# A change to a kernel

A Trainium2 kernel in Tile for eight cores. Each change is traced through the code before it is run; then its result is given, and at the end why.

## The inputs

From the reference program:

~~~python
kernel_name = 'mk_seq_postln_d2_jaxref_r8_a2d4ea'
~~~

The reference program's inputs, by name, type and shape, before any split over the cores:

~~~text
L0_attn_x: bfloat16 [8, 256, 256]
L0_attn_W_in: bfloat16 [1024, 256]
L0_attn_conv_w: bfloat16 [512, 1, 4]
L0_attn_conv_b: bfloat16 [512]
L0_attn_W_out: bfloat16 [256, 512]
L0_attn_W_mlp1: bfloat16 [1024, 256]
L0_attn_W_mlp2: bfloat16 [256, 1024]
L0_ffn_gate_w: bfloat16 [32, 256]
L0_ffn_Wg: bfloat16 [32, 256, 96]
L0_ffn_Wu: bfloat16 [32, 256, 96]
L0_ffn_Wd: bfloat16 [32, 96, 256]
L0_ffn_cWg: bfloat16 [16, 256, 128]
L0_ffn_cWu: bfloat16 [16, 256, 128]
L0_ffn_cWd: bfloat16 [16, 128, 256]
L1_attn_Wq: bfloat16 [256, 2048]
L1_attn_bq: bfloat16 [2048]
L1_attn_Wk: bfloat16 [256, 512]
L1_attn_bk: bfloat16 [512]
L1_attn_Wv: bfloat16 [256, 512]
L1_attn_bv: bfloat16 [512]
L1_attn_Wo: bfloat16 [2048, 256]
L1_attn_bo: bfloat16 [256]
L1_ffn_gate_weight: bfloat16 [16, 256]
L1_ffn_gate_up_weights: bfloat16 [16, 352, 256]
L1_ffn_down_weights: bfloat16 [16, 256, 176]
L1_ffn_shared_gate_up: bfloat16 [704, 256]
L1_ffn_shared_down: bfloat16 [256, 352]
~~~

## The kernel

This version passes the check below. Parts that the changes do not touch are left out, as marked.

~~~python
import contextlib
import concourse.bass as bass
import concourse.tile as tile
from concourse import mybir
F32 = mybir.dt.float32
F16 = mybir.dt.float16
BF16 = mybir.dt.bfloat16
ACT = mybir.ActivationFunctionType
ALU = mybir.AluOpType
AX = mybir.AxisListType
ENG = mybir.EngineType
PSUM = bass.MemoryType.PSUM
CHIP = [list(range(8))]
HALF = (slice(0, 128), slice(128, 256))
def input_shard_spec():
    ax = ("core_a", "core_b", "hbm")
    return {
        "L0_attn_x": (ax, None, None),
        "L0_ffn_Wg": (ax, None, None),
        "L0_ffn_Wu": (ax, None, None),
        "L0_ffn_cWg": (ax, None, None),
        "L0_ffn_cWu": (ax, None, None),
        "L1_ffn_gate_up_weights": (ax, None, None),
        "L1_ffn_down_weights": (None, ax, None),
        "L1_ffn_shared_down": (ax, None),
    }
class _K:
    def __init__(self, tc, ins, outs):
        self.tc, self.nc, self.ins, self.outs = tc, tc.nc, ins, outs
    def run(self):
        tc = self.tc
        with contextlib.ExitStack() as st:
            self.const = st.enter_context(tc.tile_pool(name="const", bufs=1))
            self.wt = st.enter_context(tc.tile_pool(name="wt", bufs=1))
            self.act = st.enter_context(tc.tile_pool(name="act", bufs=1))
            self.tmp = st.enter_context(tc.tile_pool(name="tmp", bufs=2))
            self.dram = st.enter_context(tc.tile_pool(name="dram", bufs=1, space=bass.MemoryType.DRAM))
            self.pmm = st.enter_context(tc.tile_pool(name="pmm", bufs=4, space=PSUM))
            self.pacc = st.enter_context(tc.tile_pool(name="pacc", bufs=2, space=PSUM))
            self.ptr = st.enter_context(tc.tile_pool(name="ptr", bufs=2, space=PSUM))
# ... lines 41 to 46 left out
    def mm4(self, name="mm"):
        return self.pmm.tile([128, 2, 256], F32, tag="mm", name=name)
    def mm(self, out, lhsT, rhs, start, stop):
        self.nc.tensor.matmul(out, lhsT, rhs, start=start, stop=stop)
    def loads(self):
        nc, ins, const, wt, act = self.nc, self.ins, self.const, self.wt, self.act
        nc.scalar.preload_act_table(ACT.Silu)
        x2 = const.tile([128, 2, 256], BF16, name="x")
        nc.sync.dma_start(out=x2[:], in_=ins["L0_attn_x"][0].rearrange("(t p) d -> p t d", t=2))
        self.x = [x2[:, t, :] for t in range(2)]
        wa = wt.tile([128, 7168], BF16, tag="wa", name="wa")
# ... lines 58 to 67 left out
        self.idh = const.tile([128, 128], F16, name="idh")
        self.idb = const.tile([128, 128], BF16, name="idb")
        self.id2 = const.tile([128, 2, 128], F16, name="id2")
        self.mhalf = const.tile([128, 2], F32, name="mhalf")
        rows = const.tile([32, 128], BF16, name="rows")
        cw16 = const.tile([128, 4, 4], BF16, name="cw16")
        g0 = const.tile([32, 256], BF16, name="g0")
        g1 = const.tile([16, 256], BF16, name="g1")
        self.bo = const.tile([128, 256], BF16, name="bo")
        nc.vector.memset(rows[:], 0.0)
        nc.vector.memset(self.mhalf[:], -0.5)
        for t in (self.idb, self.idh):
            nc.vector.memset(t[:], 1.0)
            nc.gpsimd.affine_select(out=t[:], in_=t[:], pattern=[[-1, 128]], compare_op=ALU.is_equal,
                                    fill=0.0, base=0, channel_multiplier=1)
        for t in range(2):
            nc.gpsimd.tensor_copy(self.id2[:, t, :], self.idh[:])
        nc.scalar.dma_start(out=cw16[:], in_=ins["L0_attn_conv_w"].rearrange("(j p) o c -> p j (o c)", p=128))
        nc.gpsimd.dma_start(out=rows[0:4, :], in_=ins["L0_attn_conv_b"].rearrange("(j p) -> j p", p=128))
        nc.scalar.dma_start(out=rows[20:24, :], in_=ins["L1_attn_bk"].rearrange("(j p) -> j p", p=128))
        nc.scalar.dma_start(out=rows[24:28, :], in_=ins["L1_attn_bv"].rearrange("(j p) -> j p", p=128))
        nc.scalar.dma_start(out=rows[4:20, :], in_=ins["L1_attn_bq"].rearrange("(j p) -> j p", p=128))
        stg = act.tile([128, 10240], BF16, tag="cwb", name="stg")
        rawB = stg[:, 0:1536].rearrange("p (a c) -> p a c", a=4)
        self.mineB = [act.tile([128, n, 4, 128], BF16, name=f"mineB{q}") for q, n in enumerate((1, 2, 2))]
        for gu, nw in enumerate(("L0_ffn_Wg", "L0_ffn_Wu")):
# ... lines 94 to 96 left out
        for gu, ns in enumerate(("L0_ffn_cWg", "L0_ffn_cWu")):
            for c in range(2):
                nc.sync.dma_start(out=self.mineB[2][:, c, gu * 2:gu * 2 + 2, :],
                                  in_=ins[ns][c].rearrange("(k p) i -> p k i", k=2))
        self.wd = wt.tile([128, 24, 256], BF16, name="wd")
        nc.sync.dma_start(out=self.wd[:], in_=ins["L0_ffn_Wd"].rearrange("e i h -> (e i) h").rearrange("(j p) h -> p j h", p=128))
        self.rawB, self.small = rawB, (rows, cw16, g0, g1)
    def loads_d(self):
        nc, ins, wt, act = self.nc, self.ins, self.wt, self.act
        raw = wt.tile([128, 7168], BF16, tag="wa", name="rawD")
        self.rawD = raw[:, 0:1536].rearrange("p (c h) -> p c h", c=6)
        self.rawS = raw[:, 1536:3072].rearrange("p (c h) -> p c h", c=6)
        for dst, src in ((self.rawD, ins["L1_ffn_gate_up_weights"].rearrange("e r h -> (e r) h")),
                         (self.rawS, ins["L1_ffn_shared_gate_up"])):
            nc.sync.dma_start(out=dst[:, 0:5, :], in_=src[0:640, :].rearrange("(c p) h -> p c h", p=128))
            nc.sync.dma_start(out=dst[0:64, 5, :], in_=src[640:704, :])
        dn = self.dn = raw[0:32, 3072:6272]
        dsrc = ins["L1_ffn_down_weights"].rearrange("e h i -> h e i")
        nc.vector.memset(dn[:, 3168:3200], 0.0)
        nc.sync.dma_start(out=dn[:, 0:2048].rearrange("h (e i) -> h e i", e=16), in_=dsrc[:, :, 0:128])
        nc.sync.dma_start(out=dn[:, 2048:2816].rearrange("h (e i) -> h e i", e=16), in_=dsrc[:, :, 128:176])
        nc.sync.dma_start(out=dn[:, 2816:3168], in_=ins["L1_ffn_shared_down"][:, :])
    def prep_d(self):
        nc, act = self.nc, self.act
        self.mineD = act.tile([128, 2, 2, 2, 128], BF16, name="mineD")
        self.mineDr = act.tile([128, 2, 2, 2, 48], BF16, name="mineDr")
        self.mineWd = act.tile([128, 25, 32], BF16, name="mineWd")
        sh = act.tile([128, 2, 2, 384], BF16, name="shT")
        self.shT = [sh[:, g] for g in range(2)]
        nc.vector.memset(sh[:, :, :, 352:384], 0.0)
        def bank():
            return self.ptr.tile([128, 1024], BF16, tag="trp", name="trp")
        for k in range(2):
            for raw, first in ((self.rawD, True), (self.rawS, False)):
                ps = bank()
                for c in range(6):
                    n = 128 if c < 5 else 64
                    nc.tensor.transpose(ps[:, c * 128:c * 128 + n], raw[0:n, c, k * 128:(k + 1) * 128], self.idb[0:n, 0:n])
                if first:
                    v = ps[:, 0:704].rearrange("p (e g i) -> p e g i", e=2, g=2)
                    nc.scalar.copy(self.mineD[:, :, k, :, :], v[:, :, :, 0:128])
                    nc.scalar.copy(self.mineDr[:, k].rearrange("p g e i -> p e g i"), v[:, :, :, 128:176])
                else:
                    nc.scalar.copy(sh[:, :, k, 0:352], ps[:, 0:704].rearrange("p (g i) -> p g i", g=2))
        ps = bank()
        for j in range(25):
            nc.tensor.transpose(ps[:, j * 32:(j + 1) * 32], self.dn[:, j * 128:(j + 1) * 128], self.idb[0:32, 0:32])
        nc.scalar.copy(self.mineWd[:].rearrange("p j h -> p (j h)"), ps[:, 0:800])
    def smalls(self):
        nc, const = self.nc, self.const
        rows, cw16, g0, g1 = self.small
        self.conv_w = const.tile([128, 4, 4], F32, name="conv_w")
        nc.vector.tensor_copy(self.conv_w[:], cw16[:])
        self.diag = [(self.act, self.wt)[b].tile([128, 2, 4, 128], BF16, tag=("mineD", "wk")[b], name=f"diag{b}") for b in range(2)]
        for i in (2, 3, 0, 1):
            for c in range(4):
                if i >= 2:
                    nc.gpsimd.tensor_scalar(self.diag[i // 2][:, i % 2, c, :], self.idb[:], self.conv_w[:, i, c:c + 1], None, op0=ALU.mult)
                else:
                    nc.scalar.activation(self.diag[i // 2][:, i % 2, c, :], self.idb[:], ACT.Copy, scale=self.conv_w[:, i, c:c + 1])
    def smalls1(self):
        nc, const = self.nc, self.const
        rows, cw16, g0, g1 = self.small
        ps = self.ptr.tile([128, 1024], BF16, tag="trp", name="trp")
        nc.tensor.transpose(ps[:, 0:32], rows[:], self.idb[0:32, 0:32])
        self.vecs = const.tile([128, 32], F32, name="vecs")
        nc.vector.tensor_copy(self.vecs[:], ps[:, 0:32])
    def smalls2(self):
        nc, const, ins = self.nc, self.const, self.ins
        rows, cw16, g0, g1 = self.small
        self.gw0 = const.tile([128, 2, 32], BF16, name="gw0")
        self.gw1 = const.tile([128, 2, 16], BF16, name="gw1")
        ps = self.ptr.tile([128, 1024], BF16, tag="trp", name="trp")
# ... lines 170 to 172 left out
        nc.scalar.copy(self.gw0[:].rearrange("p k e -> p (k e)"), ps[:, 0:64])
        nc.scalar.copy(self.gw1[:].rearrange("p k e -> p (k e)"), ps[:, 64:96])
        self.qscale = float(1.0 / (128.0 ** 0.5))
        self.bqs = const.tile([128, 16], F32, name="bqs")
        nc.vector.tensor_scalar(self.bqs[:], self.vecs[:, 4:20], self.qscale, None, op0=ALU.mult)
    def gather_b(self):
        nc, tc, wt = self.nc, self.tc, self.wt
        for n, q in ((0, 0), (1, 1), (1, 2)):
            nc.gpsimd.tensor_copy(self.mineB[n][:, q - n], self.rawB[:, :, q * 128:(q + 1) * 128])
        self.Bt = [wt.tile([128, 8, n, 4, 128], BF16, tag=f"b{q}", name=f"B{q}") for q, n in enumerate((1, 2, 2))]
        self.send(self.Bt, self.mineB, ["p n a i -> p (n a i)"] * 3, ["p r n a i -> p r (n a i)"] * 3, ["R p f -> S p R f"] * 3)
    def gather_d(self):
        wt = self.wt
        self.D = wt.tile([128, 8, 2, 4, 128], BF16, tag="b1", name="D")
        self.Dr = wt.tile([128, 4, 8, 96], BF16, tag="b0", name="Dr")
        self.wdT = wt.tile([128, 8, 800], BF16, tag="wa", name="wdT")
        self.send([self.D, self.Dr, self.wdT], [self.mineD, self.mineDr, self.mineWd],
                  ["p e k g i -> p (e k g i)", "p k g e i -> p (k g) (e i)", "p j h -> p (j h)"],
                  ["p r e a i -> p r (e a i)", "p a r i -> p a r i", "p r f -> p r f"],
                  ["R p f -> S p R f", "R p a i -> S p a R i", "R p f -> S p R f"])
    def send(self, dst, src, spat, dpat, pats):
        with self.tc.collective(replica_groups=CHIP, shared_outs=[d[:] for d in dst], sems=len(dst)) as cc:
            incs = [cc.remote_dma_broadcast_einops(d[:].rearrange(dp), s[:].rearrange(sp), remote_sem=sem, repeat=p)
                    for sem, d, s, sp, dp, p in zip(cc.sems, dst, src, spat, dpat, pats)]
            for sem, inc, d in zip(cc.sems, incs, dst):
                cc.wait_inc(sem, inc, acquire=[d[:]])
    def loads_b2(self):
        nc, ins, wt = self.nc, self.ins, self.wt
        self.cwd = wt.tile([128, 16, 256], BF16, name="cwd")
        nc.gpsimd.memset(self.cwd[:, 0, 0:2], 0.0)
        nc.sync.dma_start(out=self.cwd[:], in_=ins["L0_ffn_cWd"].rearrange("e p h -> p e h"))
    def loads_c(self):
        nc, ins, wt = self.nc, self.ins, self.wt
        self.wk = wt.tile([128, 2, 512], BF16, name="wk")
        self.wv = wt.tile([128, 2, 512], BF16, name="wv")
        self.wq = wt.tile([128, 2, 2048], BF16, name="wq")
        self.wo = wt.tile([128, 16, 256], BF16, name="wo")
        for w, nm in ((self.wk, "Wk"), (self.wv, "Wv"), (self.wq, "Wq")):
            nc.sync.dma_start(out=w[:], in_=ins["L1_attn_" + nm].rearrange("(p k) c -> p k c", k=2))
        nc.sync.dma_start(out=self.wo[:], in_=ins["L1_attn_Wo"].rearrange("(h p) c -> p h c", p=128))
    def trans(self, src16, dst, t, inter=False, eng=None):
        nc = self.nc
        ps = self.ptr.tile([128, 2, 128], F16, tag="trp", name="trh")
        for k in range(2):
            s = src16.rearrange("t (p k) -> t k p", k=2)[:, k, :] if inter else src16[:, k * 128:(k + 1) * 128]
            nc.tensor.transpose(ps[:, k, :], s, self.idh[:])
        if eng is nc.scalar:
            nc.scalar.copy(dst[:, :, HALF[t]], ps[:])
        else:
            nc.vector.tensor_copy(dst[:, :, HALF[t]], ps[:])
    def norm_sum(self, ps, resid, scale=None):
        nc, tmp = self.nc, self.tmp
        x2 = tmp.tile([128, 256], F32, name="x2")
        if scale is None:
            nc.vector.tensor_tensor(x2[:], ps, resid[:], op=ALU.add)
        else:
            nc.vector.scalar_tensor_tensor(x2[:], ps, scale, resid[:], op0=ALU.mult, op1=ALU.add)
        st = tmp.tile([128, 6], F32, name="bnst")
        nc.vector.bn_stats(st[:], x2[:])
        mv = tmp.tile([128, 2], F32, name="bnmv")
        nc.vector.bn_aggr(mv[:], st[:])
        r = tmp.tile([128, 1], F32, name="rs_r")
        v = tmp.tile([128, 1], F32, name="rs_v")
        nc.vector.tensor_scalar(v[:], mv[:, 1:2], 1e-5, None, op0=ALU.add)
        nc.gpsimd.tensor_tensor(r[:], v[:], self.mhalf[:, 0:1], op=ALU.pow)
        return x2, mv, r
    def norm_hi(self, s, out):
        x2, mv, r = s
        self.nc.vector.tensor_scalar(out, x2[:], mv[:, 0:1], r[:], op0=ALU.subtract, op1=ALU.mult)
    def norm_full(self, s, out):
        x2, mv, r = s
        nmr = self.tmp.tile([128, 1], F32, name="nmr")
        self.nc.vector.tensor_scalar(nmr[:], mv[:, 0:1], r[:], -1.0, op0=ALU.mult, op1=ALU.mult)
        self.nc.scalar.activation(out, x2[:], ACT.Identity, scale=r[:], bias=nmr[:])
    def stage_a(self):
        nc, act, tmp = self.nc, self.act, self.tmp
        hT = [act.tile([128, 2, 256], F16, tag=f"a{16 + i}", name=f"hT{i}") for i in range(2)]
        ss = tmp.tile([128, 2], F32, name="ss")
        sq0, sq1 = (tmp.tile([128, 256], F32, tag="x2", name="sq") for _ in range(2))
        nc.vector.scalar_tensor_tensor(sq0[:], self.x[0], 1.0, self.x[0], op0=ALU.mult, op1=ALU.mult, accum_out=ss[:, 0:1])
        nc.scalar.activation(sq1[:], self.x[1], ACT.Square, accum_out=ss[:, 1:2])
        v = tmp.tile([128, 2], F32, name="rx_v")
        nc.vector.tensor_scalar(v[:], ss[:], 1e-24, 1.0 / 256, op0=ALU.max, op1=ALU.mult)
        rx = tmp.tile([128, 2], F32, name="rx")
        nc.gpsimd.tensor_tensor(rx[:], v[:], self.mhalf[:], op=ALU.pow)
        hi = [tmp.tile([128, 256], F16, name="h_hi") for t in range(2)]
        lo = [tmp.tile([128, 256], F16, name="h_lo") for t in range(2)]
        for t in range(2):
            nc.vector.tensor_scalar(hi[t][:], self.x[t], rx[:, t:t + 1], None, op0=ALU.mult)
        for t in range(2):
            nc.vector.scalar_tensor_tensor(lo[t][:], self.x[t], rx[:, t:t + 1], hi[t][:], op0=ALU.mult, op1=ALU.subtract)
        for t in range(2):
            self.trans(hi[t][:], hT[0], t, eng=nc.scalar)
        for t in range(2):
            self.trans(lo[t][:], hT[1], t)
        self.smalls()
        rows, cw16, g0, g1 = self.small
        ins = self.ins
        def proj(dst, e0):
            for p in range(2):
                for k in range(2):
                    self.mm(dst, self.w_in[:, k, e0:e0 + 128], hT[p][:, k, :], p + k == 0, p + k == 2)
        xp = {}
        xh = self.wt.tile([128, 2, 4, 260], F16, tag="wq", name="xh")
        nc.gpsimd.memset(xh[:, :, :, 0:4], 0.0)
        def split(b):
            for j in (2 * b, 2 * b + 1):
                nc.scalar.copy(xh[:, 0, j, 4:260], xp[b][:, j % 2, :])
                nc.vector.tensor_tensor(xh[:, 1, j, 4:260], xp[b][:, j % 2, :], xh[:, 0, j, 4:260], op=ALU.subtract)
        def conv(b):
            cv = self.mm4("cv")
            for j in (2 * b, 2 * b + 1):
                n = 0
                for p in range(2):
                    for c in range(4):
                        self.mm(cv[:, j % 2, :], self.diag[j // 2][:, j % 2, c, :], xh[:, p, j, c + 1:c + 257], n == 0, n == 7)
                        n += 1
            return cv
        szx = self.wt.tile([128, 2, 4, 256], F32, tag="wo", name="szx")
        sz, sx = szx[:, 0], szx[:, 1]
        yf = [act.tile([128, 256], F32, tag=f"oT{j}", name=f"yf{j}") for j in range(4)]
        ys = [act.tile([128, 2, 256], F16, tag=f"oT{4 + j}", name=f"ys{j}") for j in range(4)]
# ... lines 295 to 325 left out
        h2T = act.tile([128, 2, 256], F16, tag="xBT", name="h2T")
        po = [self.pacc.tile([128, 256], F32, tag="acc_ps", name="po") for _ in range(2)]
        for t in range(2):
            n = 0
            for j in (2, 3, 0, 1):
                for y in range(2):
                    self.mm(po[t][:], ys[j][:, y, HALF[t]], self.w_out[:, j, :], n == 0, n == 7)
                    n += 1
        x1 = [act.tile([128, 256], F32, tag=f"xB{t}", name=f"x1_{t}") for t in range(2)]
        xx1 = [act.tile([128, 256], F32, tag=f"V{t}", name=f"xx1_{t}") for t in range(2)]
        h2 = [tmp.tile([128, 256], F16, tag="h_hi", name="h2") for t in range(2)]
        for t in range(2):
            nc.vector.tensor_tensor(h2[t][:], po[t][:], self.x[t], op=ALU.add)
            nc.vector.tensor_tensor(x1[t][:], po[t][:], self.x[t], op=ALU.add)
            self.trans(h2[t][:], h2T, t)
        ss2 = tmp.tile([128, 2], F32, name="ss2")
        for t in range(2):
            nc.gpsimd.tensor_tensor(xx1[t][:], x1[t][:], self.x[t], op=ALU.add)
            sq = tmp.tile([128, 256], F32, tag="x2", name="sq")
            nc.scalar.activation(sq[:], x1[t][:], ACT.Square, accum_out=ss2[:, t:t + 1])
        rl = [(act, self.wt)[t].tile([128, 8, 128], F16, tag=("kT", "wv")[t], name=f"rl{t}") for t in range(2)]
        for t in range(2):
            for b in range(2):
                ps = self.pmm.tile([128, 4, 128], F32, tag="mm", name="m1")
# ... lines 350 to 357 left out
        v2 = tmp.tile([128, 2], F32, name="rx_v")
        nc.vector.tensor_scalar(v2[:], ss2[:], 1e-24, 1.0 / 256, op0=ALU.max, op1=ALU.mult)
        r2 = tmp.tile([128, 2], F32, name="rx")
        nc.gpsimd.tensor_tensor(r2[:], v2[:], self.mhalf[:], op=ALU.pow)
        self.smalls2()
        self.xA = [act.tile([128, 256], F32, name=f"xA{t}") for t in range(2)]
        self.xAT, self.xATl = (act.tile([128, 2, 256], F16, name=n) for n in ("xAT", "xATl"))
        pm = []
        for t in range(2):
            pm.append(self.pacc.tile([128, 256], F32, tag="acc_ps", name="pm"))
            for j in range(8):
                self.mm(pm[t][:], rl[t][:, j, :], self.w_m2[:, j, :], j == 0, j == 7)
        S, hi = [], []
        for t in range(2):
            S.append(self.norm_sum(pm[t][:], xx1[t], r2[:, t:t + 1]))
            hi.append(tmp.tile([128, 256], F16, tag="h_lo", name="sp_hi"))
        self.lo = [tmp.tile([128, 256], F16, name=f"sp_lo{t}") for t in range(2)]
        for t in range(2):
            self.norm_hi(S[t], hi[t][:])
            self.trans(hi[t][:], self.xAT, t)
        for t in range(2):
            self.norm_full(S[t], self.xA[t][:])
            nc.gpsimd.tensor_tensor(self.lo[t][:], self.xA[t][:], hi[t][:], op=ALU.subtract)
    def route_logits(self, srcs, gw, E):
        lg = self.ptr.tile([128, 2, 32], F32, tag="trp", name="lg")
        for t in range(2):
            n = 0
            for src in srcs:
                for k in range(2):
                    self.mm(lg[:, t, 0:E], src[:, k, HALF[t]], gw[:, k, :], n == 0, n == 2 * len(srcs) - 1)
                    n += 1
        return lg
    def route_1(self, lg, E):
        nc, tmp = self.nc, self.tmp
        m8 = tmp.tile([128, 2, 8], F32, name="m8")
        nb = tmp.tile([128, 2], F32, name="nb")
# ... lines 394 to 396 left out
        th = tmp.tile([128, 2, E], F32, name="th")
# ... lines 398 to 400 left out
    def route_2(self, lg, m8, th, E, renorm):
        nc, tmp = self.nc, self.tmp
        den = tmp.tile([128, 2, E], F32, name="den")
        nc.vector.tensor_scalar(den[:], th[:], -1.0, 1.0, op0=ALU.mult, op1=ALU.add)
        nc.vector.reciprocal(den[:], den[:])
        ex = tmp.tile([128, 2, E], F32, name="ex")
        mk = tmp.tile([128, 2, E], F32, name="mk")
        sm = tmp.tile([128, 2], F32, name="sm")
# ... lines 409 to 415 left out
        rs = tmp.tile([128, 2], F32, name="rsum")
        nc.vector.reciprocal(rs[:], sm[:])
        return mk, rs
    def route_t(self, cwh, n, dst):
        nc = self.nc
        ps = self.ptr.tile([48, 256], F16, tag="trp", name="cwp")
        for t in range(2):
            nc.tensor.transpose(ps[0:n, HALF[t]], cwh[:, t, 0:n], self.idh[:])
        nc.vector.tensor_copy(dst, ps[0:n, :])
    def gu_alloc(self, jj):
        g, u = self.mm4("g"), self.mm4("u")
        return g, u
    def gu_mm(self, jj, w, gu, col, xT, ts):
        for i, dst in enumerate(gu):
            for q in range(w):
                for k in range(2):
                    self.mm(dst[:, q, ts], col(jj * 2 + q, i, k), xT[:, k, ts], k == 0, k == 1)
    def gu_act(self, jj, w, gu, name):
        nc = self.nc
        sg = self.tmp.tile([128, 2, 256], F16, tag="PT", name="sg", bufs=3)
        nc.scalar.activation(sg[:, 0:w], gu[0][:, 0:w], ACT.Silu)
        at = self.act.tile([128, 2, 256], F16, tag=f"a{jj}", name=f"{name}{jj}")
        nc.vector.tensor_tensor(at[:, 0:w], sg[:, 0:w], gu[1][:, 0:w], op=ALU.mult)
        return at
    def ffn(self, ntile, ncw, col, xT, name, route, cwb_of, first_mult, per):
        nc = self.nc
        npair = (ntile + 1) // 2
        a, done = [], 0
        ncp = (ncw + 1) // 2
        def mult(upto):
            nonlocal done
            cwb = cwb_of()
            while done < min(upto, ncp):
                w = min(2, ncw - 2 * done)
                nc.vector.tensor_tensor(a[done][:, 0:w], a[done][:, 0:w], cwb[:, done * 2:done * 2 + w, :], op=ALU.mult)
                done += 1
        full = slice(0, 256)
        g0, g1 = self.gu_alloc(0), self.gu_alloc(1)
        for t in range(2):
            self.gu_mm(0, 2, g0, col, xT, HALF[t])
            self.gu_mm(1, 2, g1, col, xT, HALF[t])
        for jj in range(npair):
            w = min(2, ntile - 2 * jj)
            if jj < 2:
                gu = (g0, g1)[jj]
            else:
                gu = self.gu_alloc(jj)
                self.gu_mm(jj, w, gu, col, xT, full)
            a.append(self.gu_act(jj, w, gu, name))
            if jj in route:
                route[jj]()
            if jj >= first_mult:
                mult(min(jj + 1, done + per))
        mult(npair)
        return a
    def down(self, ntile, a, wcol, t):
        ps = self.pacc.tile([128, 256], F32, tag="acc_ps", name="dn")
        for j in range(ntile):
            self.mm(ps[:], a[j // 2][:, j % 2, HALF[t]], wcol(j), j == 0, j == ntile - 1)
        return ps
    def stage_b(self):
        nc, act, tmp = self.nc, self.act, self.tmp
        S = {}
        def r0():
            for t in range(2):
                self.trans(self.lo[t][:], self.xATl, t, eng=nc.scalar)
            S["lg"] = self.route_logits((self.xAT, self.xATl), self.gw0, 32)
            S["m8"], S["th"] = self.route_1(S["lg"], 32)
        def r1():
            mk, rs = self.route_2(S["lg"], S["m8"], S["th"], 32, True)
            cwh = tmp.tile([128, 2, 48], F16, name="cwh")
            sp = tmp.tile([128, 2, 16], F32, name="spair")
# ... lines 488 to 494 left out
        def r2():
            cwT = act.tile([48, 256], F16, name="cwT")
            self.route_t(S["cwh"], 48, cwT[:])
            cwd_ = self.dram.tile([48, 256], F16, name="cwdram")
            nc.sync.dma_start(out=cwd_[:], in_=cwT[:])
            cwb = act.tile([128, 40, 256], F16, tag="cwb", name="cwb")
# ... lines 501 to 508 left out
        def col(j, gu, k):
            if j < 8:
                return self.Bt[0][:, j, 0, gu * 2 + k, :]
            i = j // 8 - 1
            return self.Bt[1 + i // 2][:, j % 8, i % 2, gu * 2 + k, :]
        a = self.ffn(40, 40, col, self.xAT, "aB", {1: r0, 2: r1, 4: r2}, lambda: S["cwb"], 11, 2)
        nc.scalar.preload_act_table(ACT.Exp)
        self.xB, self.xBT = [], act.tile([128, 2, 256], F16, name="xBT")
        wcol = lambda j: self.wd[:, 3 * (j % 8) + j // 8, :] if j < 24 else self.cwd[:, 2 * (j % 8) + (j - 24) // 8, :]
        ps = [self.down(40, a, wcol, 0), None]
        for t in range(2):
            s = self.norm_sum(ps[t][:], self.xA[t])
            hi = tmp.tile([128, 256], F16, tag="h_lo", name="sp_hi")
            self.norm_hi(s, hi[:])
            if t == 0:
                ps[1] = self.down(40, a, wcol, 1)
            self.trans(hi[:], self.xBT, t, inter=True)
            if t == 0:
                self.c_pre(0)
                self.prep_d()
            xb = act.tile([128, 256], F32, name=f"xB{t}")
            self.norm_full(s, xb[:])
            self.xB.append(xb)
        self.gather_d()
        for xb in self.xB:
            nc.gpsimd.tensor_tensor(xb[:], xb[:], self.bo[:], op=ALU.add)
    def c_pre(self, t):
        if t == 0:
            self.kps = [self.mm4("kps") for _ in range(2)]
            self.qps = {p: self.mm4("qps") for p in range(2)}
        xT = self.xBT
        for v in range(4):
            for k in range(2):
                self.mm(self.kps[v // 2][:, v % 2, HALF[t]], self.wk[:, k, v * 128:(v + 1) * 128], xT[:, k, HALF[t]], k == 0, k == 1)
        for p in range(2):
            for q in range(2):
                self.q_mm(p, q, HALF[t])
    def q_mm(self, p, q, ts):
        h = 2 * p + q
        for k in range(2):
            self.mm(self.qps[p][:, q, ts], self.wq[:, k, h * 128:(h + 1) * 128], self.xBT[:, k, ts], k == 0, k == 1)
    def stage_c(self):
        nc, act, tmp = self.nc, self.act, self.tmp
        xT = self.xBT
        self.c_pre(1)
        kT = act.tile([128, 4, 256], F16, name="kT")
        qT = {}
        def q_evac(p, both_act=False):
            qT[p] = act.tile([128, 2, 256], F16, tag=f"a{p}", name=f"qT{p}")
            for q in range(2):
                h = 2 * p + q
                if q or both_act:
                    nc.scalar.activation(qT[p][:, q, :], self.qps[p][:, q, :], ACT.Identity, bias=self.bqs[:, h:h + 1], scale=self.qscale)
                else:
                    nc.vector.tensor_scalar(qT[p][:, q, :], self.qps[p][:, q, :], self.qscale, self.bqs[:, h:h + 1], op0=ALU.mult, op1=ALU.add)
        def k_evac(v, eng):
            if eng is nc.scalar:
                nc.scalar.activation(kT[:, v, :], self.kps[v // 2][:, v % 2, :], ACT.Identity, bias=self.vecs[:, 20 + v:21 + v])
            else:
                nc.vector.tensor_scalar(kT[:, v, :], self.kps[v // 2][:, v % 2, :], self.vecs[:, 20 + v:21 + v], None, op0=ALU.add)
# ... lines 569 to 571 left out
        V = []
        def v_proj(t):
            ps = self.pacc.tile([128, 512], F32, tag="acc_ps", name="mmv")
            for k in range(2):
                self.mm(ps[:], xT[:, k, HALF[t]], self.wv[:, k, :], k == 0, k == 1)
            vt = act.tile([128, 512], F16, name=f"V{t}")
            nc.scalar.copy(vt[:], ps[:])
            V.append(vt)
        Ss, Ps, sms, dg, PTs, oT, pos = {}, {}, {}, {}, {}, [], {}
        def st_S(h):
            Ss[h] = self.mm4("S")
            for t in range(2):
                self.mm(Ss[h][:, t, :], qT[h // 2][:, h % 2, HALF[t]], kT[:, h // 4, :], True, True)
            nm = tmp.tile([128, 2], F32, name="nm", bufs=4)
            nc.vector.tensor_reduce(nm[:], Ss[h][:], axis=AX.X, op=ALU.max, negate=True)
            Ps[h] = tmp.tile([128, 2, 256], F16, name="P", bufs=5)
            sms[h] = tmp.tile([128, 2], F32, name="psm", bufs=5)
            for t in range(2):
                nc.scalar.activation(Ps[h][:, t, :], Ss[h][:, t, :], ACT.Exp, bias=nm[:, t:t + 1], accum_out=sms[h][:, t:t + 1])
        def st_R(h):
            rs = tmp.tile([128, 2], F32, name="prs", bufs=4)
            nc.vector.reciprocal(rs[:], sms[h][:])
            dg[h] = tmp.tile([128, 2, 128], F16, name="dg", bufs=4)
            nc.gpsimd.tensor_tensor(dg[h][:], self.id2[:], rs[:].rearrange("p (t o) -> p t o", o=1).to_broadcast([128, 2, 128]), op=ALU.mult)
        def st_T(h):
            pT = self.ptr.tile([128, 2, 256], F32, tag="trp", name="pTp")
            for t in range(2):
                for kt in range(2):
                    self.mm(pT[:, kt, HALF[t]], Ps[h][:, t, HALF[kt]], dg[h][:, t, :], True, True)
            PTs[h] = tmp.tile([128, 2, 256], F16, name="PT", bufs=3)
            if h % 4 == 3:
                nc.scalar.copy(PTs[h][:], pT[:])
            else:
                nc.vector.tensor_copy(PTs[h][:], pT[:])
        def st_V(h):
            kv = h // 4
            if h % 2 == 0:
                pos[h // 2] = self.pacc.tile([128, 2, 256], F32, tag="acc_ps", name="po")
            for kt in range(2):
                self.mm(pos[h // 2][:, h % 2, :], V[kt][:, kv * 128:(kv + 1) * 128], PTs[h][:, kt, :], kt == 0, kt == 1)
            if h % 2:
                o = act.tile([128, 2, 256], F16, tag=f"oT{h // 2}", name=f"oT{h // 2}")
                nc.scalar.activation(o[:], pos[h // 2][:], ACT.Identity, bias=self.vecs[:, 24 + kv:25 + kv])
                oT.append(o)
        wo_ps = []
        def st_W(t, h0, h1):
            for h in range(h0, h1):
                self.mm(wo_ps[t][:, 0, :], oT[h // 2][:, h % 2, HALF[t]], self.wo[:, h, :], h == 0, h == 15)
        LT, LV = 3, 4
# ... lines 621 to 642 left out
        wo_ps = [self.mm4("wo_ps") for _ in range(2)]
# ... lines 644 to 656 left out
        self.xC, self.xCT = [], act.tile([128, 2, 256], F16, tag="mineB0", name="xCT")
        st_W(1, 12, 16)
        N, hi = [], []
        for t in range(2):
            N.append(self.norm_sum(wo_ps[t][:, 0, :], self.xB[t]))
            hi.append(tmp.tile([128, 256], F16, tag="h_lo", name="sp_hi"))
        for t in range(2):
            self.norm_hi(N[t], hi[t][:])
            self.trans(hi[t][:], self.xCT, t)
        for t in range(2):
            xc = act.tile([128, 256], F32, tag=f"mineB{t + 1}", name=f"xC{t}")
            self.norm_full(N[t], xc[:])
            self.xC.append(xc)
    def stage_d(self):
        nc, act, tmp = self.nc, self.act, self.tmp
        S = {}
        def r0():
            S["lg"] = self.route_logits((self.xCT,), self.gw1, 16)
            S["m8"], S["th"] = self.route_1(S["lg"], 16)
        def r1():
            mk, rs = self.route_2(S["lg"], S["m8"], S["th"], 16, False)
            cwh = tmp.tile([128, 2, 48], F16, name="cwh")
            for t in range(2):
                nc.vector.tensor_scalar(cwh[:, t, 0:16].rearrange("p (e r) -> p r e", e=2), mk[:, t].rearrange("p (r e) -> p r e", e=2),
                                        rs[:, t:t + 1], None, op0=ALU.mult)
            S["cwh"] = cwh
        def r2():
            cwT = act.tile([16, 256], F16, name="cwT1")
            self.route_t(S["cwh"], 16, cwT[:])
            cwx = self.dram.tile([16, 256], F16, name="cwx")
            nc.sync.dma_start(out=cwx[:], in_=cwT[:])
            cwb = act.tile([128, 40, 256], F16, tag="cwb", name="cwb1")
# ... lines 689 to 701 left out
        def col(j, gu, k):
            if j < 16:
                return self.D[:, j % 8, j // 8, k * 2 + gu, :]
            if j < 22:
                return self.Dr[:, k * 2 + gu].rearrange("p r i -> p (r i)")[:, (j - 16) * 128:(j - 15) * 128]
            return self.shT[gu][:, k, (j - 22) * 128:(j - 21) * 128]
        def wcol(j):
            i = 2 * (j % 8) + j // 8 if j < 16 else j
            return self.wdT[:, :, i * 32:(i + 1) * 32]
        a = self.ffn(25, 22, col, self.xCT, "aD", {0: r0, 1: r1, 3: r2}, lambda: S["cwb"], 9, 2)
        fin = [act.tile([128, 256], BF16, tag=f"a{18 + t}", name=f"fin{t}") for t in range(2)]
        both = self.wt.tile([128, 2, 8, 256], BF16, tag="b2", name="every")
        every = [both[:, t] for t in range(2)]
        out = self.outs[0].rearrange("r (t p) d -> t p r d", p=128)
        with self.tc.collective(replica_groups=CHIP, shared_outs=[both[:]], sems=2) as cc:
            ps = [self.down(25, a, wcol, t) for t in range(2)]
            incs = []
            for t in range(2):
# ... lines 720 to 722 left out
            for t in range(2):
                cc.wait_inc(cc.sems[t], incs[t], acquire=[every[t]])
            for t in range(2):
                nc.sync.dma_start(out=out[t], in_=every[t])
def kernel(tc: tile.TileContext, ins: dict, outs: list) -> None:
    _K(tc, ins, outs).run()
~~~

## The check

Each version is built for the chip and then run in the instruction-level simulator with its race detector on. The run must end, and the outputs must be finite and agree with the reference within bounds. A version can fail by a data race, a semaphore race, a deadlock, NaN or inf, wrong values, a read of memory that it has not written, or a refusal by the build. The simulator fills memory that was never written with NaN and refuses most reads of bytes that still belong to an earlier tile. Tile gives a tile its slot at its first write; tiles of one tag take their slots in the order in which the code first writes them, while other ready work may be reordered; a deadlock over slots is found when the kernel is built.

## Change 1, to the kernel above

~~~diff
--- before.py
+++ after.py
@@ -74,6 +74,7 @@
         g0 = const.tile([32, 256], BF16, name="g0")
         g1 = const.tile([16, 256], BF16, name="g1")
         self.bo = const.tile([128, 256], BF16, name="bo")
+        self.bv = const.tile([128, 512], BF16, name="bv")
         nc.vector.memset(rows[:], 0.0)
         nc.vector.memset(self.mhalf[:], -0.5)
         for t in (self.idb, self.idh):
@@ -84,9 +85,6 @@
             nc.gpsimd.tensor_copy(self.id2[:, t, :], self.idh[:])
         nc.scalar.dma_start(out=cw16[:], in_=ins["L0_attn_conv_w"].rearrange("(j p) o c -> p j (o c)", p=128))
         nc.gpsimd.dma_start(out=rows[0:4, :], in_=ins["L0_attn_conv_b"].rearrange("(j p) -> j p", p=128))
-        nc.scalar.dma_start(out=rows[20:24, :], in_=ins["L1_attn_bk"].rearrange("(j p) -> j p", p=128))
-        nc.scalar.dma_start(out=rows[24:28, :], in_=ins["L1_attn_bv"].rearrange("(j p) -> j p", p=128))
-        nc.scalar.dma_start(out=rows[4:20, :], in_=ins["L1_attn_bq"].rearrange("(j p) -> j p", p=128))
         stg = act.tile([128, 10240], BF16, tag="cwb", name="stg")
         rawB = stg[:, 0:1536].rearrange("p (a c) -> p a c", a=4)
         self.mineB = [act.tile([128, n, 4, 128], BF16, name=f"mineB{q}") for q, n in enumerate((1, 2, 2))]
@@ -98,8 +96,6 @@
             for c in range(2):
                 nc.sync.dma_start(out=self.mineB[2][:, c, gu * 2:gu * 2 + 2, :],
                                   in_=ins[ns][c].rearrange("(k p) i -> p k i", k=2))
-        self.wd = wt.tile([128, 24, 256], BF16, name="wd")
-        nc.sync.dma_start(out=self.wd[:], in_=ins["L0_ffn_Wd"].rearrange("e i h -> (e i) h").rearrange("(j p) h -> p j h", p=128))
         self.rawB, self.small = rawB, (rows, cw16, g0, g1)
     def loads_d(self):
         nc, ins, wt, act = self.nc, self.ins, self.wt, self.act
@@ -126,8 +122,8 @@
         nc.vector.memset(sh[:, :, :, 352:384], 0.0)
         def bank():
             return self.ptr.tile([128, 1024], BF16, tag="trp", name="trp")
-        for k in range(2):
-            for raw, first in ((self.rawD, True), (self.rawS, False)):
+        for raw, first in ((self.rawD, True), (self.rawS, False)):
+            for k in range(2):
                 ps = bank()
                 for c in range(6):
                     n = 128 if c < 5 else 64
@@ -136,24 +132,26 @@
                     v = ps[:, 0:704].rearrange("p (e g i) -> p e g i", e=2, g=2)
                     nc.scalar.copy(self.mineD[:, :, k, :, :], v[:, :, :, 0:128])
                     nc.scalar.copy(self.mineDr[:, k].rearrange("p g e i -> p e g i"), v[:, :, :, 128:176])
+                    yield
                 else:
                     nc.scalar.copy(sh[:, :, k, 0:352], ps[:, 0:704].rearrange("p (g i) -> p g i", g=2))
+                yield
         ps = bank()
         for j in range(25):
             nc.tensor.transpose(ps[:, j * 32:(j + 1) * 32], self.dn[:, j * 128:(j + 1) * 128], self.idb[0:32, 0:32])
         nc.scalar.copy(self.mineWd[:].rearrange("p j h -> p (j h)"), ps[:, 0:800])
-    def smalls(self):
-        nc, const = self.nc, self.const
-        rows, cw16, g0, g1 = self.small
-        self.conv_w = const.tile([128, 4, 4], F32, name="conv_w")
-        nc.vector.tensor_copy(self.conv_w[:], cw16[:])
-        self.diag = [(self.act, self.wt)[b].tile([128, 2, 4, 128], BF16, tag=("mineD", "wk")[b], name=f"diag{b}") for b in range(2)]
-        for i in (2, 3, 0, 1):
+        yield
+    def diags(self, js, eng):
+        nc = self.nc
+        if not hasattr(self, "diag"):
+            self.diag = [(self.act, self.wt)[b].tile([128, 2, 4, 128], BF16, tag=("mineD", "wk")[b], name=f"diag{b}") for b in range(2)]
+        for j in js:
             for c in range(4):
-                if i >= 2:
-                    nc.gpsimd.tensor_scalar(self.diag[i // 2][:, i % 2, c, :], self.idb[:], self.conv_w[:, i, c:c + 1], None, op0=ALU.mult)
+                dst, w = self.diag[j // 2][:, j % 2, c, :], self.conv_w[:, j, c:c + 1]
+                if eng is nc.scalar:
+                    nc.scalar.activation(dst, self.idb[:], ACT.Copy, scale=w)
                 else:
-                    nc.scalar.activation(self.diag[i // 2][:, i % 2, c, :], self.idb[:], ACT.Copy, scale=self.conv_w[:, i, c:c + 1])
+                    eng.tensor_scalar(dst, self.idb[:], w, None, op0=ALU.mult)
     def smalls1(self):
         nc, const = self.nc, self.const
         rows, cw16, g0, g1 = self.small
@@ -176,30 +174,37 @@
         self.bqs = const.tile([128, 16], F32, name="bqs")
         nc.vector.tensor_scalar(self.bqs[:], self.vecs[:, 4:20], self.qscale, None, op0=ALU.mult)
     def gather_b(self):
-        nc, tc, wt = self.nc, self.tc, self.wt
-        for n, q in ((0, 0), (1, 1), (1, 2)):
-            nc.gpsimd.tensor_copy(self.mineB[n][:, q - n], self.rawB[:, :, q * 128:(q + 1) * 128])
+        nc, wt = self.nc, self.wt
+        def pack(n, q):
+            return lambda: nc.gpsimd.tensor_copy(self.mineB[n][:, q - n], self.rawB[:, :, q * 128:(q + 1) * 128])
         self.Bt = [wt.tile([128, 8, n, 4, 128], BF16, tag=f"b{q}", name=f"B{q}") for q, n in enumerate((1, 2, 2))]
-        self.send(self.Bt, self.mineB, ["p n a i -> p (n a i)"] * 3, ["p r n a i -> p r (n a i)"] * 3, ["R p f -> S p R f"] * 3)
+        self.send(self.Bt, self.mineB, ["p n a i -> p (n a i)"] * 3, ["p r n a i -> p r (n a i)"] * 3, ["R p f -> S p R f"] * 3,
+                  [(pack(0, 0),), (pack(1, 1), pack(1, 2)), ()])
     def gather_d(self):
         wt = self.wt
         self.D = wt.tile([128, 8, 2, 4, 128], BF16, tag="b1", name="D")
         self.Dr = wt.tile([128, 4, 8, 96], BF16, tag="b0", name="Dr")
-        self.wdT = wt.tile([128, 8, 800], BF16, tag="wa", name="wdT")
+        self.wdT = wt.tile([128, 8, 800], BF16, tag="b2", name="wdT")
         self.send([self.D, self.Dr, self.wdT], [self.mineD, self.mineDr, self.mineWd],
                   ["p e k g i -> p (e k g i)", "p k g e i -> p (k g) (e i)", "p j h -> p (j h)"],
                   ["p r e a i -> p r (e a i)", "p a r i -> p a r i", "p r f -> p r f"],
-                  ["R p f -> S p R f", "R p a i -> S p a R i", "R p f -> S p R f"])
-    def send(self, dst, src, spat, dpat, pats):
+                  ["R p f -> S p R f", "R p a i -> S p a R i", "R p f -> S p R f"], [()] * 3)
+    def send(self, dst, src, spat, dpat, pats, prep):
         with self.tc.collective(replica_groups=CHIP, shared_outs=[d[:] for d in dst], sems=len(dst)) as cc:
-            incs = [cc.remote_dma_broadcast_einops(d[:].rearrange(dp), s[:].rearrange(sp), remote_sem=sem, repeat=p)
-                    for sem, d, s, sp, dp, p in zip(cc.sems, dst, src, spat, dpat, pats)]
+            incs = []
+            for sem, d, s, sp, dp, p, pre in zip(cc.sems, dst, src, spat, dpat, pats, prep):
+                for f in pre:
+                    f()
+                incs.append(cc.remote_dma_broadcast_einops(d[:].rearrange(dp), s[:].rearrange(sp), remote_sem=sem, repeat=p))
             for sem, inc, d in zip(cc.sems, incs, dst):
                 cc.wait_inc(sem, inc, acquire=[d[:]])
     def loads_b2(self):
         nc, ins, wt = self.nc, self.ins, self.wt
+        self.wd = wt.tile([128, 24, 256], BF16, name="wd")
         self.cwd = wt.tile([128, 16, 256], BF16, name="cwd")
-        nc.gpsimd.memset(self.cwd[:, 0, 0:2], 0.0)
+        for t in (self.wd, self.cwd):
+            nc.gpsimd.memset(t[:, 0, 0:2], 0.0)
+        nc.sync.dma_start(out=self.wd[:], in_=ins["L0_ffn_Wd"].rearrange("e i h -> (e i) h").rearrange("(j p) h -> p j h", p=128))
         nc.sync.dma_start(out=self.cwd[:], in_=ins["L0_ffn_cWd"].rearrange("e p h -> p e h"))
     def loads_c(self):
         nc, ins, wt = self.nc, self.ins, self.wt
@@ -207,6 +212,7 @@
         self.wv = wt.tile([128, 2, 512], BF16, name="wv")
         self.wq = wt.tile([128, 2, 2048], BF16, name="wq")
         self.wo = wt.tile([128, 16, 256], BF16, name="wo")
+        nc.sync.dma_start(out=self.bv[:], in_=ins["L1_attn_bv"].rearrange("(o d) -> o d", o=1).to_broadcast([128, 512]))
         for w, nm in ((self.wk, "Wk"), (self.wv, "Wv"), (self.wq, "Wq")):
             nc.sync.dma_start(out=w[:], in_=ins["L1_attn_" + nm].rearrange("(p k) c -> p k c", k=2))
         nc.sync.dma_start(out=self.wo[:], in_=ins["L1_attn_Wo"].rearrange("(h p) c -> p h c", p=128))
@@ -220,7 +226,7 @@
             nc.scalar.copy(dst[:, :, HALF[t]], ps[:])
         else:
             nc.vector.tensor_copy(dst[:, :, HALF[t]], ps[:])
-    def norm_sum(self, ps, resid, scale=None):
+    def norm_add(self, ps, resid, scale=None):
         nc, tmp = self.nc, self.tmp
         x2 = tmp.tile([128, 256], F32, name="x2")
         if scale is None:
@@ -229,13 +235,28 @@
             nc.vector.scalar_tensor_tensor(x2[:], ps, scale, resid[:], op0=ALU.mult, op1=ALU.add)
         st = tmp.tile([128, 6], F32, name="bnst")
         nc.vector.bn_stats(st[:], x2[:])
+        return x2, st
+    def norm_rs(self, x2, st):
+        nc, tmp = self.nc, self.tmp
         mv = tmp.tile([128, 2], F32, name="bnmv")
         nc.vector.bn_aggr(mv[:], st[:])
-        r = tmp.tile([128, 1], F32, name="rs_r")
         v = tmp.tile([128, 1], F32, name="rs_v")
         nc.vector.tensor_scalar(v[:], mv[:, 1:2], 1e-5, None, op0=ALU.add)
+        r = tmp.tile([128, 1], F32, name="rs_r")
         nc.gpsimd.tensor_tensor(r[:], v[:], self.mhalf[:, 0:1], op=ALU.pow)
         return x2, mv, r
+    def norm_sum(self, ps, resid, scale=None):
+        return self.norm_rs(*self.norm_add(ps, resid, scale))
+    def norm2(self, ps, resid, scale, dst):
+        hi = [self.tmp.tile([128, 256], F16, tag="h_lo", name="sp_hi") for t in range(2)]
+        s0 = self.norm_sum(ps[0], resid[0], scale[0])
+        a1 = self.norm_add(ps[1], resid[1], scale[1])
+        self.norm_hi(s0, hi[0][:])
+        s1 = self.norm_rs(*a1)
+        self.trans(hi[0][:], dst, 0)
+        self.norm_hi(s1, hi[1][:])
+        self.trans(hi[1][:], dst, 1)
+        return [s0, s1], hi
     def norm_hi(self, s, out):
         x2, mv, r = s
         self.nc.vector.tensor_scalar(out, x2[:], mv[:, 0:1], r[:], op0=ALU.subtract, op1=ALU.mult)
@@ -251,6 +272,11 @@
         sq0, sq1 = (tmp.tile([128, 256], F32, tag="x2", name="sq") for _ in range(2))
         nc.vector.scalar_tensor_tensor(sq0[:], self.x[0], 1.0, self.x[0], op0=ALU.mult, op1=ALU.mult, accum_out=ss[:, 0:1])
         nc.scalar.activation(sq1[:], self.x[1], ACT.Square, accum_out=ss[:, 1:2])
+        rows, cw16, g0, g1 = self.small
+        ins = self.ins
+        self.conv_w = self.const.tile([128, 4, 4], F32, name="conv_w")
+        nc.vector.tensor_copy(self.conv_w[:], cw16[:])
+        nc.scalar.dma_start(out=rows[20:24, :], in_=ins["L1_attn_bk"].rearrange("(j p) -> j p", p=128))
         v = tmp.tile([128, 2], F32, name="rx_v")
         nc.vector.tensor_scalar(v[:], ss[:], 1e-24, 1.0 / 256, op0=ALU.max, op1=ALU.mult)
         rx = tmp.tile([128, 2], F32, name="rx")
@@ -261,13 +287,15 @@
             nc.vector.tensor_scalar(hi[t][:], self.x[t], rx[:, t:t + 1], None, op0=ALU.mult)
         for t in range(2):
             nc.vector.scalar_tensor_tensor(lo[t][:], self.x[t], rx[:, t:t + 1], hi[t][:], op0=ALU.mult, op1=ALU.subtract)
+        self.diags((1,), nc.gpsimd)
+        self.diags((3,), nc.scalar)
         for t in range(2):
             self.trans(hi[t][:], hT[0], t, eng=nc.scalar)
+        self.diags((2,), nc.vector)
+        nc.scalar.dma_start(out=rows[4:20, :], in_=ins["L1_attn_bq"].rearrange("(j p) -> j p", p=128))
         for t in range(2):
             self.trans(lo[t][:], hT[1], t)
-        self.smalls()
-        rows, cw16, g0, g1 = self.small
-        ins = self.ins
+        self.diags((0,), nc.vector)
         def proj(dst, e0):
             for p in range(2):
                 for k in range(2):
@@ -325,19 +353,21 @@
         self.loads_b2()
         h2T = act.tile([128, 2, 256], F16, tag="xBT", name="h2T")
         po = [self.pacc.tile([128, 256], F32, tag="acc_ps", name="po") for _ in range(2)]
-        for t in range(2):
-            n = 0
-            for j in (2, 3, 0, 1):
-                for y in range(2):
+        n = 0
+        for j in (2, 3, 0, 1):
+            for y in range(2):
+                for t in range(2):
                     self.mm(po[t][:], ys[j][:, y, HALF[t]], self.w_out[:, j, :], n == 0, n == 7)
-                    n += 1
+                n += 1
         x1 = [act.tile([128, 256], F32, tag=f"xB{t}", name=f"x1_{t}") for t in range(2)]
         xx1 = [act.tile([128, 256], F32, tag=f"V{t}", name=f"xx1_{t}") for t in range(2)]
         h2 = [tmp.tile([128, 256], F16, tag="h_hi", name="h2") for t in range(2)]
         for t in range(2):
             nc.vector.tensor_tensor(h2[t][:], po[t][:], self.x[t], op=ALU.add)
+        for t in range(2):
+            self.trans(h2[t][:], h2T, t, eng=(nc.vector, nc.scalar)[t])
+        for t in range(2):
             nc.vector.tensor_tensor(x1[t][:], po[t][:], self.x[t], op=ALU.add)
-            self.trans(h2[t][:], h2T, t)
         ss2 = tmp.tile([128, 2], F32, name="ss2")
         for t in range(2):
             nc.gpsimd.tensor_tensor(xx1[t][:], x1[t][:], self.x[t], op=ALU.add)
@@ -367,14 +397,8 @@
             pm.append(self.pacc.tile([128, 256], F32, tag="acc_ps", name="pm"))
             for j in range(8):
                 self.mm(pm[t][:], rl[t][:, j, :], self.w_m2[:, j, :], j == 0, j == 7)
-        S, hi = [], []
-        for t in range(2):
-            S.append(self.norm_sum(pm[t][:], xx1[t], r2[:, t:t + 1]))
-            hi.append(tmp.tile([128, 256], F16, tag="h_lo", name="sp_hi"))
+        S, hi = self.norm2([p[:] for p in pm], xx1, [r2[:, t:t + 1] for t in range(2)], self.xAT)
         self.lo = [tmp.tile([128, 256], F16, name=f"sp_lo{t}") for t in range(2)]
-        for t in range(2):
-            self.norm_hi(S[t], hi[t][:])
-            self.trans(hi[t][:], self.xAT, t)
         for t in range(2):
             self.norm_full(S[t], self.xA[t][:])
             nc.gpsimd.tensor_tensor(self.lo[t][:], self.xA[t][:], hi[t][:], op=ALU.subtract)
@@ -513,22 +537,30 @@
             return self.Bt[1 + i // 2][:, j % 8, i % 2, gu * 2 + k, :]
         a = self.ffn(40, 40, col, self.xAT, "aB", {1: r0, 2: r1, 4: r2}, lambda: S["cwb"], 11, 2)
         nc.scalar.preload_act_table(ACT.Exp)
-        self.xB, self.xBT = [], act.tile([128, 2, 256], F16, name="xBT")
+        self.xBT = act.tile([128, 2, 256], F16, name="xBT")
         wcol = lambda j: self.wd[:, 3 * (j % 8) + j // 8, :] if j < 24 else self.cwd[:, 2 * (j % 8) + (j - 24) // 8, :]
-        ps = [self.down(40, a, wcol, 0), None]
-        for t in range(2):
-            s = self.norm_sum(ps[t][:], self.xA[t])
-            hi = tmp.tile([128, 256], F16, tag="h_lo", name="sp_hi")
-            self.norm_hi(s, hi[:])
-            if t == 0:
-                ps[1] = self.down(40, a, wcol, 1)
-            self.trans(hi[:], self.xBT, t, inter=True)
-            if t == 0:
-                self.c_pre(0)
-                self.prep_d()
-            xb = act.tile([128, 256], F32, name=f"xB{t}")
-            self.norm_full(s, xb[:])
-            self.xB.append(xb)
+        ps = [self.pacc.tile([128, 256], F32, tag="acc_ps", name="dn") for t in range(2)]
+        def down(t, j0, j1):
+            for j in range(j0, j1):
+                self.mm(ps[t][:], a[j // 2][:, j % 2, HALF[t]], wcol(j), j == 0, j == 39)
+        down(0, 0, 40)
+        s0 = self.norm_sum(ps[0][:], self.xA[0])
+        hi = [tmp.tile([128, 256], F16, tag="h_lo", name="sp_hi") for t in range(2)]
+        xb = [act.tile([128, 256], F32, name=f"xB{t}") for t in range(2)]
+        prep = self.prep_d()
+        for j in range(0, 25, 5):
+            down(1, j, j + 5)
+            next(prep)
+        self.norm_hi(s0, hi[0][:])
+        self.trans(hi[0][:], self.xBT, 0, inter=True)
+        self.norm_full(s0, xb[0][:])
+        down(1, 25, 40)
+        self.c_pre(0)
+        s1 = self.norm_sum(ps[1][:], self.xA[1])
+        self.norm_hi(s1, hi[1][:])
+        self.trans(hi[1][:], self.xBT, 1, inter=True)
+        self.norm_full(s1, xb[1][:])
+        self.xB = xb
         self.gather_d()
         for xb in self.xB:
             nc.gpsimd.tensor_tensor(xb[:], xb[:], self.bo[:], op=ALU.add)
@@ -575,7 +607,7 @@
             for k in range(2):
                 self.mm(ps[:], xT[:, k, HALF[t]], self.wv[:, k, :], k == 0, k == 1)
             vt = act.tile([128, 512], F16, name=f"V{t}")
-            nc.scalar.copy(vt[:], ps[:])
+            nc.vector.tensor_tensor(vt[:], ps[:], self.bv[:], op=ALU.add)
             V.append(vt)
         Ss, Ps, sms, dg, PTs, oT, pos = {}, {}, {}, {}, {}, [], {}
         def st_S(h):
@@ -594,15 +626,12 @@
             dg[h] = tmp.tile([128, 2, 128], F16, name="dg", bufs=4)
             nc.gpsimd.tensor_tensor(dg[h][:], self.id2[:], rs[:].rearrange("p (t o) -> p t o", o=1).to_broadcast([128, 2, 128]), op=ALU.mult)
         def st_T(h):
-            pT = self.ptr.tile([128, 2, 256], F32, tag="trp", name="pTp")
+            pT = self.ptr.tile([128, 2, 256], F16, tag="trp", name="pTp")
             for t in range(2):
                 for kt in range(2):
                     self.mm(pT[:, kt, HALF[t]], Ps[h][:, t, HALF[kt]], dg[h][:, t, :], True, True)
             PTs[h] = tmp.tile([128, 2, 256], F16, name="PT", bufs=3)
-            if h % 4 == 3:
-                nc.scalar.copy(PTs[h][:], pT[:])
-            else:
-                nc.vector.tensor_copy(PTs[h][:], pT[:])
+            nc.vector.tensor_copy(PTs[h][:], pT[:])
         def st_V(h):
             kv = h // 4
             if h % 2 == 0:
@@ -611,7 +640,7 @@
                 self.mm(pos[h // 2][:, h % 2, :], V[kt][:, kv * 128:(kv + 1) * 128], PTs[h][:, kt, :], kt == 0, kt == 1)
             if h % 2:
                 o = act.tile([128, 2, 256], F16, tag=f"oT{h // 2}", name=f"oT{h // 2}")
-                nc.scalar.activation(o[:], pos[h // 2][:], ACT.Identity, bias=self.vecs[:, 24 + kv:25 + kv])
+                nc.scalar.copy(o[:], pos[h // 2][:])
                 oT.append(o)
         wo_ps = []
         def st_W(t, h0, h1):
@@ -656,13 +685,7 @@
         st_W(0, 12, 16)
         self.xC, self.xCT = [], act.tile([128, 2, 256], F16, tag="mineB0", name="xCT")
         st_W(1, 12, 16)
-        N, hi = [], []
-        for t in range(2):
-            N.append(self.norm_sum(wo_ps[t][:, 0, :], self.xB[t]))
-            hi.append(tmp.tile([128, 256], F16, tag="h_lo", name="sp_hi"))
-        for t in range(2):
-            self.norm_hi(N[t], hi[t][:])
-            self.trans(hi[t][:], self.xCT, t)
+        N, hi = self.norm2([p[:, 0, :] for p in wo_ps], self.xB, [None, None], self.xCT)
         for t in range(2):
             xc = act.tile([128, 256], F32, tag=f"mineB{t + 1}", name=f"xC{t}")
             self.norm_full(N[t], xc[:])
@@ -710,7 +733,7 @@
             return self.wdT[:, :, i * 32:(i + 1) * 32]
         a = self.ffn(25, 22, col, self.xCT, "aD", {0: r0, 1: r1, 3: r2}, lambda: S["cwb"], 9, 2)
         fin = [act.tile([128, 256], BF16, tag=f"a{18 + t}", name=f"fin{t}") for t in range(2)]
-        both = self.wt.tile([128, 2, 8, 256], BF16, tag="b2", name="every")
+        both = self.wt.tile([128, 2, 8, 256], BF16, tag="wa", name="every")
         every = [both[:, t] for t in range(2)]
         out = self.outs[0].rearrange("r (t p) d -> t p r d", p=128)
         with self.tc.collective(replica_groups=CHIP, shared_outs=[both[:]], sems=2) as cc:
~~~

### Trace

1. The diff, in order.
- `loads`: adds `bv` [128,512] BF16 in const (1 KiB per partition); moves the bk and bq row loads; drops the bv row load; moves the `wd` load.
- `prep_d`: swaps the loops, adds `yield` in three places, becomes a generator.
- `smalls` becomes `diags(js, eng)`; `conv_w` moves to `stage_a`.
- `gather_b`, `send`: the three packs run as closures inside the collective.
- `gather_d`: `wdT` moves from tag wa to b2; `every` moves from b2 to wa.
- `loads_b2`: `wd` is allocated, gated by a memset, and loaded.
- `loads_c`: broadcast load of `bv`.
- `norm_sum` splits into `norm_add` and `norm_rs`; `norm2` is new, used in stages A and C.
- `stage_a`: `diags` calls, `po` loops interleaved, `h2` transposes split over engines.
- `stage_b`: `down(1)` in pieces of five with `next(prep)`.
- `stage_c`: V bias through `bv`; `pT` becomes F16; `o` becomes a plain copy.

2. Rows and vecs. Rows 24:28 are no longer loaded, but `nc.vector.memset(rows[:], 0.0)` writes them, so the transpose in `smalls1` reads defined bytes. Is column 24+kv of `vecs` still used? The only printed reader, the bias of `o`, is gone. The call site of `smalls1` is among left-out lines, so whether it follows the moved bk and bq loads is not shown.

3. `diags`. Calls are j = 1 (gpsimd), 3 (scalar), 2 (vector), 0 (vector). Each writes `diag[j // 2][:, j % 2, c, :]`, so (0,1), (1,1), (1,0), (0,0) with c = 0..3: all 16 blocks that `conv` reads. `conv_w` is copied from `cw16` before the first call, under the same name. Every operand is in SBUF, which gpsimd may use. Closed by the four calls.

4. `send` with closures. For n=0 the pack is `pack(0,0)`, then the broadcast of `mineB[0]`; for n=1, `pack(1,1)` writes index 0 and `pack(1,2)` index 1 before the broadcast of `mineB[1]`; `mineB[2]` comes from DMA. Loop variables are bound as function arguments, so late binding does not strike. The call with `[()] * 3` runs nothing. The write precedes the send in each trip.

5. V bias. Softmax rows sum to one through `dg`, so adding bv to V before the product equals adding it to the output. Column kv*128+d of `bv` matches `V[kt][:, kv*128:(kv+1)*128]`. The add has one PSUM input (`ps`) and one SBUF input (`bv`), within the limit of one PSUM tensor for VectorE. `bv` is written by the DMA in `loads_c`, the same function that loads `wv`.

6. `norm2`. Takes two `h_lo`, two `x2`, two `bnst`; `tmp` has bufs=2. Order: s0, a1, hi[0], s1, trans 0, hi[1], trans 1. No third tile of a tag is needed before an earlier one is released. In `po`, n goes 0..7 for each t, so start at n=0 and stop at n=7 hold for both tiles, which are separate `pacc` banks. Fine.

7. Tags b2 and wa. `Bt[2]` in b2 is read by the up/gate products of stage B, complete in the code before `gather_d`. `every` in wa follows `rawD`, whose readers are in `prep_d`. Both are ordered by tile release.

8. `pT` as F16. The Trainium skill's PSUM page gives TensorE output as fp32 on trn2 except for transposes, and `self.mm` is a plain matmul. Does the builder refuse it? Start and stop are both True, so nothing accumulates across instructions in low precision, and bytes are 1 KiB in one bank. No printed line or message shows a refusal for this form; it remains a risk of an H, undecided.

9. The generator. `prep = self.prep_d()` runs nothing until the first `next`. How many yields does it hold? In the loop `for raw, first in (rawD True, rawS False)` and k = 0, 1, the first branch ends with its own `yield`, then the loop body ends with `yield` at the depth of the `if`.
- rawD, k=0: yields 1 (inside the branch) and 2.
- rawD, k=1: yields 3 and 4.
- rawS, k=0: yield 5.
- rawS, k=1: yield 6.
- after the 25 transposes and the `mineWd` copy: yield 7.

So seven yields.

10. The caller: `for j in range(0, 25, 5)` gives j = 0, 5, 10, 15, 20, five trips, one `next(prep)` each. Trip 1 (j=0) does the memset of sh, the bank for rawD k=0, and the `mineD`, `mineDr` copies, stopping at yield 1. Trip 2 goes straight to yield 2, emitting nothing. Trip 3 does rawD k=1 up to yield 3. Trip 4 reaches yield 4, again nothing. Trip 5 (j=20) does rawS k=0 and stops at yield 5. Then comes `down(1, 25, 40)`, c_pre, the norm and `self.gather_d()`. Is `prep` resumed later? It is a local of `stage_b`, and the lines after the loop up to `gather_d` are all printed with no further `next`.

11. What is left undone. Never emitted: `nc.scalar.copy(sh[:, :, 1, 0:352], ...)` for rawS k=1, and the whole `mineWd` block, `nc.scalar.copy(self.mineWd[:]..., ps[:, 0:800])`. `self.mineWd` is allocated in trip 1, so the attribute exists and Python raises nothing. `gather_d` then broadcasts `self.mineWd` as "p j h -> p (j h)", 800 columns that no instruction wrote under that tile. Later `col` reads `self.shT[gu][:, 1, ...]` for j = 22..24, where only columns 352:384 were set by the memset. Both are reads of unwritten memory; the first is the broadcast source.

12. Could an earlier tile's bytes make it finite? The slot would be NaN or another tile's bytes, and the tile itself has no writer. Both readings are the same class.

13. Weighing. The missing `mineWd` write holds on every schedule. The F16 `pT` would be met at build if refused, but no printed line decides it. The forecast is a read of never-written memory at the `gather_d` broadcast of `mineWd`, with the half of `shT` as a second instance.

Verdict before the run: it reads memory that it has not written, or goes out of bounds (chance of passing: 3 in 100).

### Result

The version was refused by the build.

~~~text
AssertionError: matmul output must be fp32 out.dtype=float16
~~~

## Trying a fix

The message refuses a matmul whose output is float16. In `st_T`, the change declares `pT` as F16, and `self.mm(pT[:, kt, HALF[t]], ...)` is a plain matmul, not a transpose. Step 8 raised this and left it undecided. The other printed `self.mm` outputs are F32; the F16 and BF16 `ptr` tiles take only transposes. Restoring F32 gives 2 * 256 * 4 = 2048 bytes, one bank, and `PTs` stays F16 through its vector copy. The refusal hides the fault of steps 9 to 11: seven yields against five `next(prep)` leave `mineWd` and half of `shT` unwritten. Dropping the inner `yield` leaves four loop yields and a final one, and keeps the five interleaved pieces the caller asks for.

~~~diff
--- before.py
+++ after.py
@@ -133,5 +133,4 @@
                     nc.scalar.copy(self.mineD[:, :, k, :, :], v[:, :, :, 0:128])
                     nc.scalar.copy(self.mineDr[:, k].rearrange("p g e i -> p e g i"), v[:, :, :, 128:176])
-                    yield
                 else:
                     nc.scalar.copy(sh[:, :, k, 0:352], ps[:, 0:704].rearrange("p (g i) -> p g i", g=2))
@@ -627,5 +626,5 @@
             nc.gpsimd.tensor_tensor(dg[h][:], self.id2[:], rs[:].rearrange("p (t o) -> p t o", o=1).to_broadcast([128, 2, 128]), op=ALU.mult)
         def st_T(h):
-            pT = self.ptr.tile([128, 2, 256], F16, tag="trp", name="pTp")
+            pT = self.ptr.tile([128, 2, 256], F32, tag="trp", name="pTp")
             for t in range(2):
                 for kt in range(2):
~~~

The F32 `pT` satisfies the assertion and takes the same single bank as in the passing kernel. The fifth `next(prep)` now stops after the `mineWd` copy, so every source of `gather_d` and both halves of `shT` are written first. What remains is the rest of the change, which the early refusal left untested: 1 KiB more for `bv`, the swapped tags b2 and wa, and the unseen `smalls1` call against the moved row loads. These look sound from the printed lines. Chance of passing: 80 in 100.

The patched version passed the check.

The run confirms that both edits together pass the check; neither was tested alone, and the patched version was not run on a chip. The patch cures the refusal and gives up F16 `pT` and two empty pauses of `prep_d`. "take only transposes" guesses at the `trp` writes in `smalls2`, which are left out. "half of `shT` unwritten" is too wide: the memset writes columns 352:384 there, so 0:352 of k=1 lacked a writer.

## Why change 1 failed

The deciding rule stands in the message and in the Trainium skill's PSUM page: on trn2 TensorE writes fp32, except transposes, which write the input dtype. The product with the diagonal `dg` moves data as a transpose would, yet `mm` calls `nc.tensor.matmul`, so the exception does not apply. Before the change `pT` was F32, which kept the same `self.mm` line legal.

On a chip. The build refuses this version, so no program exists and nothing reaches a chip.

The trace in hindsight. Step 8 went wrong. It quoted the fp32 rule, noted that `self.mm` is a plain matmul, and then closed with "No printed line or message shows a refusal for this form". That assumed the builder might let through an output the engine cannot write. The rule and the call together decided that the output is illegal, and a refusal by the build comes before any read. Step 13 therefore ranked last what is met first.

Steps 9 to 11 counted the yields correctly. No run shows that fault alone: the build refused the version first, and the patched version already carries both edits.

Step 12 is loose. It speaks of the slot of `mineWd`, but Tile gives a slot at the first write, and in the failing version `mineWd` has no write.

To carry over. When a change narrows the dtype of a PSUM tile, find which call fills it: on trn2 `transpose` may write its input's 16-bit dtype, but a plain `matmul` must write fp32, even when it multiplies by a diagonal to transpose.
